# A change to a kernel

A Trainium2 kernel in raw Bass. Each change is traced through the code before it is run; then its result is given, and at the end why.

## The inputs

The reference program's inputs, by name, type and shape:

~~~text
x: float32 [32, 128, 256]
ctx_1024: float32 [32, 128, 256]
g_xattn: float32 [1]
g_ffn: float32 [1]
L0_xattn_Wi: float32 [256, 256]
L0_xattn_bi: float32 [256]
L0_xattn_Wg: float32 [256, 256]
L0_xattn_bg: float32 [256]
L0_xattn_A: float32 [256, 256]
L0_xattn_Bm: float32 [256, 256]
L0_xattn_Wo: float32 [256, 256]
L0_xattn_bo: float32 [256]
L0_xattn_decay: float32 [1, 16, 1]
L0_ffn_W1: float32 [1024, 256]
L0_ffn_b1: float32 [1024]
L0_ffn_W2: float32 [256, 1024]
L0_ffn_b2: float32 [256]
~~~

## The kernel

This version passes the check below. Parts that the changes do not touch are left out, as marked.

~~~python
import concourse.bass as bass
from concourse import mybir
from contextlib import ExitStack
def build(nc, x_in, ctx_in, wsq_in, w1_in, w2_in, cols_in, rows_in, out):
    f32 = mybir.dt.float32
    f32r = mybir.dt.float32r
    f16 = mybir.dt.float16
    bf16 = mybir.dt.bfloat16
    i32 = mybir.dt.int32
    ALU = mybir.AluOpType
    ACT = mybir.ActivationFunctionType
    AX = mybir.AxisListType
    P = 128
    NC, _, TILES, D = x_in.shape
    K = D // P
    B = ctx_in.shape[3]
    T = ctx_in.shape[4]
    N = B * T
    F = w1_in.shape[2] // P
    PAIRS = F // 2
    LN_EPS, Q_EPS = 1e-5, 1e-5
    STATE_SCALE = 2.0 ** 4
    OUT_SCALE = 2.0 ** 12
    NORM_SCALE = 2.0 ** 10
    WEIGHT_TOP = 2.0 ** 8
    HIDDEN_TOP = 2.0 ** 13
    HIDDEN_BOUND = float(D)
    assert K == 2 and T * B * K <= 512 and TILES * P == N and F % 2 == 0 and NC % 2 == 0
    C_BI, C_BG, C_DECAY, C_B1 = 0, K, 2 * K, 3 * K
    C_GX, C_GF = 3 * K + F, 3 * K + F + 1
    NCOLS = 3 * K + F + 2
    WI, WG, BM, WA, WO = range(5)
    ctx = ExitStack()
    with ctx:
        def sb(name, shape, dt=f32):
            return ctx.enter_context(nc.sbuf_tensor(name, shape, dt))
        def sem(name):
            return ctx.enter_context(nc.semaphore(name))
        wsq = [sb(f"wsq{n}", [P, K, D]) for n in range(5)]
        wi_hi, wi_lo = sb("wi_hi", [P, K, D], f32r), sb("wi_lo", [P, K, D], f32r)
        wg_hi, wg_lo = sb("wg_hi", [P, K, D], f32r), sb("wg_lo", [P, K, D], f32r)
        bm_hi, bm_lo = sb("bm_hi", [P, K, D], f32r), sb("bm_lo", [P, K, D], f32r)
        aw_hi, aw_lo = sb("aw_hi", [P, K, D], f32r), sb("aw_lo", [P, K, D], f32r)
        scaled = {n: sb(f"scaled_{n}", [P, K, D]) for n in ("a", "bm", "aw", "wo")}
        a_hi, a_lo = sb("a_hi", [P, K, D], f16), sb("a_lo", [P, K, D], f16)
        wo_hi, wo_lo = sb("wo_hi", [P, K, D], f16), sb("wo_lo", [P, K, D], f16)
        w1_raw, w2_raw = sb("w1_raw", [P, K, F * P]), sb("w2_raw", [P, F, D])
        w1_q, w2_q = sb("w1_q", [P, K, F * P], bf16), sb("w2_q", [P, F, D], bf16)
        below = sb("below", [P, F * D // 4])
        w_abs, unused = sb("w_abs", [P, 2 * F, D]), sb("unused", [P, 1])
        cols = sb("cols", [P, NCOLS])
        rows = sb("rows", [P, 2, D])
        bo_g, b2_g = sb("bo_g", [P, D]), sb("b2_g", [P, D])
        b1_s = sb("b1_s", [P, F])
        ident = sb("ident", [P, P])
        ones = sb("ones", [P, P])
        idle = sb("idle", [P, D], bf16)
        minus_half, eps = sb("minus_half", [P, TILES]), sb("eps", [P, TILES])
        mx = sb("mx", [P, 3])
        mx_t = sb("mx_t", [3, 1])
        mx_d = sb("mx_d", [3, 3])
        top = sb("top", [P, 3])
        pow2 = sb("pow2", [P, 3])
        inv = sb("inv", [P, 3])
        sc = sb("sc", [P, 8])
        S_A, S_CH, I_CH, S_WO, S_W1, S_H = (sc[:, n:n + 1] for n in range(6))
        gates = sb("gates", [P, 2])
        gate_sc = sb("gate_sc", [P, 2])
        gsum = sb("gsum", [P, 2 * F])
        gpart = sb("gpart", [P, 2])
        thr = sb("thr", [P, 2])
        thr_n = sb("thr_n", [P, 2])
        x_norm = sb("x_norm", [P, 2, TILES, D])
        x_res = sb("x_res", [P, 2, TILES, D])
        cx = sb("cx", [P, 2, K, B, T])
        cx2 = sb("cx2", [P, K, B, T])
        keep = sb("keep", [P, K, B, T])
# ... lines 78 to 83 left out
        inp = sb("inp", [P, K, N])
# ... lines 85 to 87 left out
        gate = sb("gate", [P, 2, K, N])
# ... lines 89 to 103 left out
        def bank(name):
            return ctx.enter_context(nc.psum_tensor(name, [P, 512], f32))
# ... lines 106 to 108 left out
        y_ps, att_ps = bank("y_ps"), bank("att_ps")
        cols_in_s, rows_in_s = sem("cols_in_s"), sem("rows_in_s")
        wsq_in_s = [sem(f"wsq_in{n}") for n in range(5)]
        w1_in_s, w2_in_s = sem("w1_in_s"), sem("w2_in_s")
# ... lines 113 to 118 left out
        dve_prep = sem("dve_prep")
        act_prep = sem("act_prep")
        pool_prep = sem("pool_prep")
        pe_prep = sem("pe_prep")
# ... lines 123 to 137 left out
        def number(q):
            return 2 * q[0] + q[1] if isinstance(q[0], int) else q[0] * 2 + q[1]
        def plus(q, d):
            return (q[0], q[1] + d)
        def upto(q, per=1, k=None):
            return number(q) * per + (per if k is None else k)
        def landed(q):
            return q[0] * 16 + (q[1] // 2 + 1) * 16
        def exists(q):
            return not isinstance(q[0], int) or 0 <= q[1] < NC
        HEAD, TAIL = 4, 4
        BODIES = NC + 2
        TURNS = (BODIES - HEAD - TAIL) // 2
        def run(eng, body):
            for n in range(HEAD):
                body((0, n))
            with eng.Fori(0, TURNS) as i:
                for u in range(2):
                    body((i, HEAD + u))
            for n in range(BODIES - TAIL, BODIES):
                body((0, n))
        def stages(c):
            if not isinstance(c[0], int):
                return plus(c, 2), plus(c, 1), c, plus(c, -1), plus(c, -2)
            return tuple(plus(c, d) if exists(plus(c, d)) else None for d in (2, 1, 0, -1, -2))
        TERNARY_AT = {(0, 6): (0,), (0, 7): (1,), (1, 0): (2,), (1, 1): (3,), (1, 3): (4,), (1, 5): (5,),
                      (1, 6): (6,), (1, 7): (7,)}
        HIDDEN_SLOTS = (0, 1, 2, 4)
        def quarter(w, n):
            size = F * D // QUARTERS
            return w[:, :, :].rearrange("p k n -> p (k n)")[:, n * size:(n + 1) * size]
        def step_cols(j):
            return slice(j * B, (j + 1) * B)
        QUARTERS = 4
        PREP = ["zero", "keep", "mx", "mx_t", "mx_d", "bound", "top", "inv", "s_a", "sc", "gates_out",
                "gpart", "gmean", "thr", "thr_n"]
        PREP += [f"{step}{n}" for n in range(2 * QUARTERS) for step in ("below", "sign")]
        done = {name: n + 1 for n, name in enumerate(PREP)}
        PPREP = ["wi", "wg", "a", "bm", "aw", "wo"]
        pdone = {name: n + 1 for n, name in enumerate(PPREP)}
        APREP = ["gates", "wi", "wg", "a", "bm", "aw", "wo", "sums"]
        APREP += [f"w1_q{n}" for n in range(QUARTERS)]
        adone = {name: n + 1 for n, name in enumerate(APREP)}
        block = ctx.enter_context(nc.Block())
        @block.sync
        def _(sp):
            def load_norm(q):
                if exists(plus(q, -2)):
                    sp.wait_ge(xh1_set, upto(plus(q, -2)))
                    sp.wait_ge(squared, upto(plus(q, -2)))
                sp.dma_start(x_norm[:, q[1] % 2, :, :], x_in[number(q)]).then_inc(x_norm_in[q[1] % 2], 16)
                sp.dma_start(cx[:, q[1] % 2, :, :, :], ctx_in[number(q)]).then_inc(cx_in[q[1] % 2], 16)
            load_norm((0, 0))
            for n in (WA, WG, BM):
                sp.dma_start(wsq[n][:, :, :], wsq_in[n]).then_inc(wsq_in_s[n], 16)
            load_norm((0, 1))
            sp.dma_start(rows[:, :, :], rows_in).then_inc(rows_in_s, 16)
            sp.dma_start(w1_raw[:, :, :], w1_in).then_inc(w1_in_s, 16)
            sp.dma_start(w2_raw[:, :, :], w2_in).then_inc(w2_in_s, 16)
            def store(q):
                sp.wait_ge(y_set, upto(q))
                sp.dma_start(out[number(q)], y[:, q[1] % 2, :, :]).then_inc(stored[q[1] % 2], 16)
            def body(c):
                norm, project, chain, attend, ffn = stages(c)
                if norm:
                    load_norm(norm)
                if chain:
                    if exists(plus(chain, -2)):
                        sp.wait_ge(x_bo_set, upto(plus(chain, -2)))
                    sp.dma_start(x_res[:, c[1] % 2, :, :], x_in[number(chain)]).then_inc(x_res_in[c[1] % 2], 16)
                if exists(plus(c, -3)):
                    store(plus(c, -3))
# ... lines 210 to 214 left out
        def _(pool):
            nc.gpsimd.memset(idle[:, :], 0.0).then_inc(idle_set, 1)
            nc.gpsimd.memset(ident[:, :], 0.0).then_inc(const_set, 1)
            nc.gpsimd.memset(ones[:, :], 1.0).then_inc(const_set, 1)
            nc.gpsimd.memset(minus_half[:, :], -0.5)
            nc.gpsimd.memset(eps[:, :], LN_EPS).then_inc(const_set, 1)
            nc.gpsimd.memset(state[:, 1, :, N - B:N], 0.0).then_inc(const_set, 1)
            pool.wait_ge(const_set, 4)
            nc.gpsimd.affine_select(out=ident[:, :], in_=ident[:, :], compare_op=ALU.not_equal, fill=1.0,
                                    base=0, pattern=[[-1, P]], channel_multiplier=1).then_inc(const_set, 1)
            def rstd1_of(q):
                pool.wait_ge(mean1, upto(q))
                nc.gpsimd.tensor_tensor(ve1[:, :], mv1[:, :, 1], eps[:, :], ALU.add).then_inc(vare1, 1)
                pool.wait_ge(vare1, upto(q))
                if exists(plus(q, -1)):
                    pool.wait_ge(xh1_set, upto(plus(q, -1)))
                nc.gpsimd.tensor_tensor(rs1[:, :], ve1[:, :], minus_half[:, :], ALU.pow).then_inc(rstd1, 1)
            def low(name, whole, high, part):
                pool.wait_ge(act_prep, adone[name])
                high = high[:, :, :] if high.dtype == f16 else high[:, :, :].bitcast(f32)
                nc.gpsimd.tensor_tensor(part[:, :, :], whole[:, :, :], high, ALU.subtract).then_inc(pool_prep, 1)
            rstd1_of((0, 0))
            low("wi", wsq[WI], wi_hi, wi_lo)
            low("wg", wsq[WG], wg_hi, wg_lo)
            rstd1_of((0, 1))
            low("a", scaled["a"], a_hi, a_lo)
            low("bm", scaled["bm"], bm_hi, bm_lo)
            low("aw", scaled["aw"], aw_hi, aw_lo)
            low("wo", scaled["wo"], wo_hi, wo_lo)
            def body(c):
                norm, project, chain, attend, ffn = stages(c)
                if attend:
                    pool.wait_ge(x_res_in[attend[1] % 2], landed(attend))
                    if isinstance(c[0], int) and c[1] == 1:
                        pool.wait_ge(dve_prep, done["gates_out"])
                    if exists(plus(attend, -1)):
                        pool.wait_ge(x1_set, upto(plus(attend, -1)))
                    nc.gpsimd.tensor_tensor(x_bo[:, :, :], x_res[:, attend[1] % 2, :, :],
                                            bo_g[:, :].unsqueeze(1).to_broadcast([P, TILES, D]), ALU.add).then_inc(x_bo_set, 1)
                if norm:
                    rstd1_of(norm)
                if attend:
                    pool.wait_ge(mean2, upto(attend))
                    nc.gpsimd.tensor_tensor(ve2[:, :], mv2[:, :, 1], eps[:, :], ALU.add).then_inc(vare2, 1)
                    pool.wait_ge(vare2, upto(attend))
                    nc.gpsimd.tensor_tensor(rs2[:, :], ve2[:, :], minus_half[:, :], ALU.pow).then_inc(rstd2, 1)
                    if exists(plus(attend, -2)):
                        pool.wait_ge(y_set, upto(plus(attend, -2)))
                    nc.gpsimd.tensor_tensor(x1_b2[:, attend[1] % 2, :, :], x1[:, :, :],
                                            b2_g[:, :].unsqueeze(1).to_broadcast([P, TILES, D]), ALU.add).then_inc(x1_b2_set, 1)
            run(pool, body)
        @block.scalar
        def _(act):
            act.dma_start(wsq[WI][:, :, :], wsq_in[WI]).then_inc(wsq_in_s[WI], 16)
            act.dma_start(cols[:, :], cols_in).then_inc(cols_in_s, 16)
            act.dma_start(wsq[WO][:, :, :], wsq_in[WO]).then_inc(wsq_in_s[WO], 16)
            act.wait_ge(const_set, 4)
            nc.scalar.activation(unused[:, :], ones[:, 0:1], ACT.Sigmoid)
            act.wait_ge(cols_in_s, 16)
            nc.scalar.activation(gates[:, :], cols[:, C_GX:C_GX + 2], ACT.Tanh).then_inc(act_prep, 1)
            def square(q):
                act.wait_ge(cx_in[q[1] % 2], landed(q))
                if exists(plus(q, -1)):
                    act.wait_ge(r_set, upto(plus(q, -1)))
                nc.scalar.activation(cx2[:, :, :, :], cx[:, q[1] % 2, :, :, :], ACT.Square).then_inc(squared, 1)
            square((0, 0))
            act.wait_ge(wsq_in_s[WI], 16)
            nc.scalar.copy(wi_hi[:, :, :], wsq[WI][:, :, :]).then_inc(act_prep, 1)
            act.wait_ge(wsq_in_s[WG], 16)
            nc.scalar.copy(wg_hi[:, :, :], wsq[WG][:, :, :]).then_inc(act_prep, 1)
            def ret_high(q):
                act.wait_ge(ret_set, upto(q))
                nc.scalar.copy(ret_hi[:, :, :], ret[:, :, :]).then_inc(ret_hi_set, 1)
            def inp_out(q):
                act.wait_ge(inp_sum, upto(q))
                for m in range(K):
                    last = nc.scalar.activation(inp[:, m, :], inp_ps[:, m * N:(m + 1) * N], ACT.Identity,
                                                bias=cols[:, C_BI + m:C_BI + m + 1])
                last.then_inc(inp_set, 1)
                act.wait_ge(inp_set, upto(q))
                nc.scalar.copy(inp_hi[:, :, :], inp[:, :, :]).then_inc(inp_hi_set, 1)
            def gate_out(q):
                act.wait_ge(gate_sum, upto(q))
                for m in range(K):
                    last = nc.scalar.activation(gate[:, q[1] % 2, m, :], ret_ps[:, m * N:(m + 1) * N], ACT.Sigmoid,
                                                bias=cols[:, C_BG + m:C_BG + m + 1])
                last.then_inc(gate_set, 1)
            def rest_high(q):
                act.wait_ge(rest_set, upto(q))
                nc.scalar.copy(rest_hi[:, :, :], rest[:, :, :]).then_inc(rest_hi_set, 1)
            def state_high(q):
                act.wait_ge(state_set, upto(q, T))
                nc.scalar.mul(s_hi[:, :, :], state[:, q[1] % 2, :, :], OUT_SCALE).then_inc(s_hi_set, 1)
            def normed_high(q):
                act.wait_ge(xh2_t, upto(q))
                nc.scalar.mul(xt_hi[:, q[1] % 2, :, :], att_ps[:, :].rearrange("p (k n) -> p k n", k=K), NORM_SCALE).then_inc(xt_hi_set, 1)
            def hidden(q, p):
                act.wait_ge(hid_sum, upto(q, PAIRS, p + 1))
                if p >= 2:
                    act.wait_ge(h_lo_set, upto(q, PAIRS, p - 1))
                elif exists(plus(q, -1)):
                    act.wait_ge(h_lo_set, upto(plus(q, -1), PAIRS, PAIRS + p - 1))
                for u in range(2):
                    last = nc.scalar.activation(hid[:, p % 2, u, :], hid_ps[p % 2][:, u * N:(u + 1) * N], ACT.Relu,
                                                bias=b1_s[:, 2 * p + u:2 * p + u + 1])
                last.then_inc(hid_set, 1)
            def hidden_high(q, p):
                act.wait_ge(hid_set, upto(q, PAIRS, p + 1))
                nc.scalar.copy(h_hi[:, 2 * p:2 * p + 2, :], hid[:, p % 2, :, :]).then_inc(h_hi_set, 1)
            def tanh_step(q, j):
                act.wait_ge(step_sum, upto(q, T, j + 1))
                nc.scalar.activation(state[:, q[1] % 2, :, step_cols(j)],
                                     pre_ps[q[1] % 2][:, :].rearrange("p (k n) -> p k n", k=K)[:, :, step_cols(j)],
                                     ACT.Tanh, scale=I_CH).then_inc(state_set, 1)
            def block_sums(lo, hi):
                for n in range(lo, hi):
                    w = (w1_raw[:, :, :].rearrange("p k n -> p (k n)") if n < F else
                         w2_raw[:, :, :].rearrange("p f n -> p (f n)"))
                    act.wait_ge(w1_in_s if n < F else w2_in_s, 16)
                    last = nc.scalar.activation(w_abs[:, n, :], w[:, n % F * D:(n % F + 1) * D], ACT.Abs,
                                                accum_out=gsum[:, n:n + 1])
                return last
            def scaled_and_high(name, high, weight, by):
                act.wait_ge(wsq_in_s[weight], 16)
                nc.scalar.mul(scaled[name][:, :, :], wsq[weight][:, :, :], by)
                nc.scalar.mul(high[:, :, :], wsq[weight][:, :, :], by).then_inc(act_prep, 1)
            ret_high((0, 0))
            square((0, 1))
            inp_out((0, 0))
            block_sums(0, F)
            act.wait_ge(dve_prep, done["s_a"])
            scaled_and_high("a", a_hi, WA, S_A)
            act.wait_ge(dve_prep, done["sc"])
            scaled_and_high("bm", bm_hi, BM, S_CH)
            scaled_and_high("aw", aw_hi, WA, S_CH)
            gate_out((0, 0))
            rest_high((0, 0))
            def body(c):
                norm, project, chain, attend, ffn = stages(c)
                peeled = c[1] if isinstance(c[0], int) else None
                if attend:
                    state_high(attend)
                for j in range(T):
                    if chain:
                        tanh_step(chain, j)
                    if j == 1 and project:
                        ret_high(project)
                    if j in HIDDEN_SLOTS and ffn:
                        hidden(ffn, HIDDEN_SLOTS.index(j))
                        hidden_high(ffn, HIDDEN_SLOTS.index(j))
                    if j == 3 and project:
                        inp_out(project)
                    if j == 5:
                        if project:
                            gate_out(project)
                        if norm:
                            square(norm)
                    if j == 6:
                        if project:
                            rest_high(project)
                        if attend:
                            normed_high(attend)
                    if peeled == 0:
                        if j == 0:
                            scaled_and_high("wo", wo_hi, WO, S_WO)
                        if j < 4:
                            last = block_sums(F + j * F // 4, F + (j + 1) * F // 4)
                            if j == 3:
                                last.then_inc(act_prep, 1)
                    for n in TERNARY_AT.get((peeled, j), ()):
                        if n < QUARTERS:
                            act.wait_ge(dve_prep, done[f"sign{n}"])
                            nc.scalar.mul(quarter(w1_q, n), quarter(w1_raw, n), S_W1).then_inc(act_prep, 1)
            run(act, body)
        @block.vector
        def _(dve):
            def prep(name, ins):
                ins.then_inc(dve_prep, 1)
                dve.wait_ge(dve_prep, done[name])
            def norm_stats(q):
                dve.wait_ge(x_norm_in[q[1] % 2], landed(q))
                for t in range(TILES):
                    last = nc.vector.bn_stats(st1[:, t, :], x_norm[:, q[1] % 2, t, :])
                last.then_inc(stats1, 1)
                dve.wait_ge(stats1, upto(q))
            def norm_mean(q):
                for t in range(TILES):
                    last = nc.vector.bn_aggr(mv1[:, t, :], st1[:, t, :])
                last.then_inc(mean1, 1)
            def norm_apply(q):
                dve.wait_ge(rstd1, upto(q))
                if exists(plus(q, -1)):
                    dve.wait_ge(xh1_t, upto(plus(q, -1)))
                for t in range(TILES):
                    last = nc.vector.tensor_scalar(xh1[:, t, :], x_norm[:, q[1] % 2, t, :], mv1[:, t, 0:1],
                                                   rs1[:, t:t + 1], ALU.subtract, ALU.mult)
                last.then_inc(xh1_set, 1)
            def scan(q):
                dve.wait_ge(squared, upto(q))
                if exists(plus(q, -1)):
                    for k in range(K):
                        last = nc.vector.scalar_tensor_tensor(
                            out=cx2[:, k, :, 0], in0=r[:, k, :, T - 1], scalar=cols[:, C_DECAY + k:C_DECAY + k + 1],
                            in1=cx2[:, k, :, 0], op0=ALU.mult, op1=ALU.add)
                    last.then_inc(r_first, 1)
                    dve.wait_ge(r_first, upto(plus(q, -1)))
                nc.vector.tensor_tensor_scan(r[:, :, :, :].rearrange("p k b t -> p (k b t)"),
                                             keep[:, :, :, :].rearrange("p k b t -> p (k b t)"),
                                             cx2[:, :, :, :].rearrange("p k b t -> p (k b t)"),
                                             0.0, ALU.mult, ALU.add).then_inc(r_set, 1)
            def retain(q):
                dve.wait_ge(xh1_t, upto(q))
                dve.wait_ge(r_set, upto(q))
                nc.vector.tensor_tensor(ret[:, :, :].rearrange("p k (t b) -> p k t b", t=T),
                                        ret_ps[:, :].rearrange("p (k t b) -> p k t b", k=K, t=T),
                                        r[:, :, :, :].rearrange("p k b t -> p k t b"), ALU.mult).then_inc(ret_set, 1)
            def ret_low(q):
                dve.wait_ge(ret_hi_set, upto(q))
                nc.vector.tensor_tensor(ret_lo[:, :, :], ret[:, :, :], ret_hi[:, :, :].bitcast(f32),
                                        ALU.subtract).then_inc(ret_lo_set, 1)
            def inp_low(q):
                dve.wait_ge(inp_hi_set, upto(q))
                nc.vector.tensor_tensor(inp_lo[:, :, :], inp[:, :, :], inp_hi[:, :, :].bitcast(f32),
                                        ALU.subtract).then_inc(inp_lo_set, 1)
            def rest_all(q):
                dve.wait_ge(gate_set, upto(q))
                nc.vector.scalar_tensor_tensor(out=rest[:, :, :], in0=gate[:, q[1] % 2, :, :], scalar=1.0,
                                               in1=inp[:, :, :], op0=ALU.subtract, op1=ALU.mult,
                                               reverse0=True).then_inc(rest_set, 1)
            def rest_low(q):
                dve.wait_ge(rest_hi_set, upto(q))
                nc.vector.tensor_tensor(rest_lo[:, :, :], rest[:, :, :], rest_hi[:, :, :].bitcast(f32),
                                        ALU.subtract).then_inc(rest_lo_set, 1)
# ... lines 448 to 466 left out
            def state_low(q):
                dve.wait_ge(s_hi_set, upto(q))
                nc.vector.scalar_tensor_tensor(out=s_lo[:, :, :], in0=state[:, q[1] % 2, :, :], scalar=OUT_SCALE,
                                               in1=s_hi[:, :, :], op0=ALU.mult, op1=ALU.subtract).then_inc(s_lo_set, 1)
            def residual(q):
                dve.wait_ge(x_bo_set, upto(q))
                if exists(plus(q, -1)):
                    dve.wait_ge(x1_b2_set, upto(plus(q, -1)))
                dve.wait_ge(att_sum, upto(q))
                nc.vector.scalar_tensor_tensor(out=x1[:, :, :], in0=att_ps[:, :].rearrange("p (t d) -> p t d", t=TILES),
                                               scalar=gate_sc[:, 0:1], in1=x_bo[:, :, :],
                                               op0=ALU.mult, op1=ALU.add).then_inc(x1_set, 1)
            def x1_stats(q):
                dve.wait_ge(x1_set, upto(q))
                for t in range(TILES):
                    last = nc.vector.bn_stats(st2[:, t, :], x1[:, t, :])
                last.then_inc(stats2, 1)
                dve.wait_ge(stats2, upto(q))
            def x1_mean(q):
                for t in range(TILES):
                    last = nc.vector.bn_aggr(mv2[:, t, :], st2[:, t, :])
                last.then_inc(mean2, 1)
            def x1_apply(q):
                dve.wait_ge(rstd2, upto(q))
                for t in range(TILES):
                    last = nc.vector.tensor_scalar(xh2[:, t, :], x1[:, t, :], mv2[:, t, 0:1], rs2[:, t:t + 1],
                                                   ALU.subtract, ALU.mult)
                last.then_inc(xh2_set, 1)
            def normed_low(q):
                dve.wait_ge(xt_hi_set, upto(q))
                nc.vector.scalar_tensor_tensor(out=xt_lo[:, q[1] % 2, :, :], in0=att_ps[:, :].rearrange("p (k n) -> p k n", k=K),
                                               scalar=NORM_SCALE, in1=xt_hi[:, q[1] % 2, :, :],
                                               op0=ALU.mult, op1=ALU.subtract).then_inc(xt_lo_set, 1)
            def hidden_low(q, p):
                dve.wait_ge(h_hi_set, upto(q, PAIRS, p + 1))
                nc.vector.tensor_tensor(h_lo[:, 2 * p:2 * p + 2, :], hid[:, p % 2, :, :],
                                        h_hi[:, 2 * p:2 * p + 2, :], ALU.subtract).then_inc(h_lo_set, 1)
            def finish(q):
                dve.wait_ge(x1_b2_set, upto(q))
                if exists(plus(q, -2)):
                    dve.wait_ge(stored[q[1] % 2], landed(plus(q, -2)))
                dve.wait_ge(y_sum, upto(q))
                nc.vector.scalar_tensor_tensor(out=y[:, q[1] % 2, :, :], in0=y_ps[:, :].rearrange("p (t d) -> p t d", t=TILES),
                                               scalar=gate_sc[:, 1:2], in1=x1_b2[:, q[1] % 2, :, :],
                                               op0=ALU.mult, op1=ALU.add).then_inc(y_set, 1)
            prep("zero", nc.vector.memset(keep[:, :, :, :], 0.0))
            norm_stats((0, 0))
            norm_mean((0, 0))
            dve.wait_ge(cols_in_s, 16)
            for k in range(K):
                last = nc.vector.tensor_scalar(keep[:, k, :, 1:T], keep[:, k, :, 1:T],
                                               cols[:, C_DECAY + k:C_DECAY + k + 1], None, ALU.add)
            prep("keep", last)
            scan((0, 0))
            norm_apply((0, 0))
            retain((0, 0))
            dve.wait_ge(wsq_in_s[WA], 16)
            nc.vector.tensor_reduce(mx[:, 0:1], wsq[WA][:, :, :], AX.XY, ALU.max, apply_absolute_value=True)
            dve.wait_ge(cols_in_s, 16)
            nc.vector.tensor_reduce(mx[:, 2:3], cols[:, C_B1:C_B1 + F], AX.X, ALU.max, apply_absolute_value=True)
            dve.wait_ge(wsq_in_s[WO], 16)
            prep("mx", nc.vector.tensor_reduce(mx[:, 1:2], wsq[WO][:, :, :], AX.XY, ALU.max, apply_absolute_value=True))
            ret_low((0, 0))
            dve.wait_ge(pe_prep, 1)
            prep("mx_t", nc.vector.tensor_reduce(mx_t[:, :], att_ps[0:3, 0:P], AX.X, ALU.max))
            prep("mx_d", nc.vector.tensor_scalar(mx_d[:, :], ident[0:3, 0:3], mx_t[:, :], None, ALU.mult))
            norm_stats((0, 1))
            norm_mean((0, 1))
            dve.wait_ge(pe_prep, 2)
            nc.vector.tensor_scalar(top[:, 0:2], y_ps[:, 0:2], 2.0 ** -60, None, ALU.max)
            prep("bound", nc.vector.tensor_scalar(top[:, 2:3], y_ps[:, 2:3], HIDDEN_BOUND, None, ALU.add))
            prep("top", nc.vector.tensor_scalar(pow2[:, :].bitcast(i32), top[:, :].bitcast(i32), 0x7F800000, None,
                                                ALU.bitwise_and))
            prep("inv", nc.vector.reciprocal(inv[:, :], pow2[:, :]))
            prep("s_a", nc.vector.tensor_scalar(S_A, inv[:, 0:1], WEIGHT_TOP, None, ALU.mult))
            nc.vector.tensor_scalar(S_CH, inv[:, 0:1], WEIGHT_TOP * STATE_SCALE, None, ALU.mult)
            nc.vector.tensor_scalar(I_CH, pow2[:, 0:1], 1.0 / (WEIGHT_TOP * STATE_SCALE), None, ALU.mult)
            nc.vector.tensor_scalar(S_WO, inv[:, 1:2], WEIGHT_TOP, None, ALU.mult)
            nc.vector.tensor_scalar(S_W1, inv[:, 2:3], HIDDEN_TOP / NORM_SCALE, None, ALU.mult)
            prep("sc", nc.vector.tensor_scalar(S_H, inv[:, 2:3], HIDDEN_TOP, None, ALU.mult))
            inp_low((0, 0))
            dve.wait_ge(act_prep, adone["gates"])
            nc.vector.tensor_scalar(gate_sc[:, 0:1], pow2[:, 1:2], 1.0 / (WEIGHT_TOP * OUT_SCALE), gates[:, 0:1],
                                    ALU.mult, ALU.mult)
            nc.vector.tensor_scalar(gate_sc[:, 1:2], pow2[:, 2:3], 1.0 / HIDDEN_TOP, gates[:, 1:2], ALU.mult, ALU.mult)
            nc.vector.tensor_scalar(b1_s[:, :], cols[:, C_B1:C_B1 + F], S_H, None, ALU.mult)
            dve.wait_ge(rows_in_s, 16)
            nc.vector.tensor_scalar(b2_g[:, :], rows[:, 1, :], gates[:, 1:2], None, ALU.mult)
            prep("gates_out", nc.vector.tensor_scalar(bo_g[:, :], rows[:, 0, :], gates[:, 0:1], None, ALU.mult))
            norm_apply((0, 1))
            rest_all((0, 0))
            scan((0, 1))
            rest_low((0, 0))
            def block_sums_of_partition():
                dve.wait_ge(act_prep, adone["sums"])
                prep("gpart", nc.vector.tensor_reduce(gpart[:, :], gsum[:, :].rearrange("p (w f) -> p w f", w=2),
                                                                  AX.X, ALU.add))
            def threshold():
                dve.wait_ge(pe_prep, 3)
                prep("gmean", nc.vector.tensor_scalar(thr[:, :], y_ps[:, 0:2], 1.0 / (F * P * D), Q_EPS,
                                                      ALU.mult, ALU.add))
                prep("thr", nc.vector.tensor_scalar(thr[:, :], thr[:, :], 0.5, None, ALU.mult))
                prep("thr_n", nc.vector.tensor_scalar(thr_n[:, :], thr[:, :], -1.0, None, ALU.mult))
            def ternary(n):
                w, piece = n // QUARTERS, n % QUARTERS
                raw = quarter((w1_raw, w2_raw)[w], piece)
                prep(f"below{n}", nc.vector.tensor_scalar(below[:, :], raw, thr_n[:, w:w + 1], None, ALU.is_lt))
                prep(f"sign{n}", nc.vector.scalar_tensor_tensor(out=raw if w == 0 else quarter(w2_q, piece), in0=raw,
                                                                scalar=thr[:, w:w + 1], in1=below[:, :],
                                                                op0=ALU.is_gt, op1=ALU.subtract))
            def body(c):
                norm, project, chain, attend, ffn = stages(c)
                peeled = c[1] if isinstance(c[0], int) else None
                for j in range(T):
# ... lines 581 to 625 left out
                            rest_low(project)
                        if attend:
                            normed_low(attend)
                        if ffn:
                            finish(ffn)
                    if peeled == 0:
                        if j == 4:
                            block_sums_of_partition()
                        if j == 5:
                            threshold()
                    for n in TERNARY_AT.get((peeled, j), ()):
                        ternary(n)
            run(dve, body)
        @block.tensor
        def _(pe):
            def parts(out_of, w_hi, w_lo, v_hi, v_lo, start=True, stop=True, blocks=range(K)):
                for m in blocks:
                    cut = slice(m * P, (m + 1) * P)
                    terms = [(w, v, k) for k in range(K) for w, v in ((w_hi, v_hi), (w_hi, v_lo), (w_lo, v_hi))]
                    for n, (w, v, k) in enumerate(terms):
                        last = nc.tensor.matmul(out_of(m), w[:, k, cut], v[:, k, :],
                                                start=start and n == 0 and (m == 0 or stop),
                                                stop=stop and n == len(terms) - 1,
                                                skip_group_check=not stop or not start)
                return last
            def normed_t(q):
                pe.wait_ge(xh1_set, upto(q))
                for t in range(TILES):
                    for k in range(K):
                        last = nc.tensor.transpose(ret_ps[:, k * N + t * P:k * N + (t + 1) * P],
                                                   xh1[:, t, k * P:(k + 1) * P], ident[:, :])
                last.then_inc(xh1_t, 1)
            def inp_product(q):
                pe.wait_ge(ret_lo_set, upto(q))
                parts(lambda m: inp_ps[:, m * N:(m + 1) * N], wi_hi, wi_lo, ret_hi, ret_lo).then_inc(inp_sum, 1)
            def gate_product(q):
                pe.wait_ge(inp_lo_set, upto(q))
                parts(lambda m: ret_ps[:, m * N:(m + 1) * N], wg_hi, wg_lo, inp_hi, inp_lo).then_inc(gate_sum, 1)
            def from_inp(q, m):
                if m == 0 and exists(plus(q, -2)):
                    pe.wait_ge(state_set, upto(plus(q, -2), T))
                parts(lambda m: pre_ps[q[1] % 2][:, m * N:(m + 1) * N], bm_hi, bm_lo, inp_hi, inp_lo,
                      start=True, stop=False, blocks=(m,))
            def from_rest(q):
                pe.wait_ge(rest_lo_set, upto(q))
                parts(lambda m: pre_ps[q[1] % 2][:, m * N:(m + 1) * N], aw_hi, aw_lo, rest_hi, rest_lo,
                      start=False, stop=False)
            def step(q, j):
                pe.wait_ge(m_hi_set, upto(q, T, j + 1))
                for m in range(K):
                    for k in range(K):
# ... lines 677 to 687 left out
            def output_product(q, t):
                if t == 0:
                    pe.wait_ge(s_lo_set, upto(q))
                cut = slice(t * P, (t + 1) * P)
                terms = [(s, w, k) for k in range(K) for s, w in ((s_hi, wo_hi), (s_hi, wo_lo), (s_lo, wo_hi))]
# ... lines 693 to 697 left out
            def x1_t(q):
                pe.wait_ge(xh2_set, upto(q))
                for t in range(TILES):
                    for k in range(K):
                        last = nc.tensor.transpose(att_ps[:, k * N + t * P:k * N + (t + 1) * P],
                                                   xh2[:, t, k * P:(k + 1) * P], ident[:, :])
                last.then_inc(xh2_t, 1)
            def hidden_product(q, p):
                if p == 0:
                    pe.wait_ge(xt_lo_set, upto(q))
                if p >= 2:
                    pe.wait_ge(hid_set, upto(q, PAIRS, p - 1))
                elif exists(plus(q, -1)):
                    pe.wait_ge(hid_set, upto(plus(q, -1), PAIRS, PAIRS + p - 1))
                par = q[1] % 2
                for u in range(2):
# ... lines 714 to 719 left out
            def y_product(q, f):
                if f == 0 and exists(plus(q, -1)):
                    pe.wait_ge(y_set, upto(plus(q, -1)))
                pe.wait_ge(h_lo_set, upto(q, PAIRS, f // 2 + 1))
                for t in range(TILES):
                    for h in (h_hi, h_lo):
                        last = nc.tensor.matmul(y_ps[:, t * D:(t + 1) * D], h[:, f, t * P:(t + 1) * P], w2_q[:, f, :],
                                                start=f == 0 and t == 0 and h is h_hi,
                                                stop=f == F - 1 and h is h_lo, skip_group_check=True)
                if f == F - 1:
                    last.then_inc(y_sum, 1)
            def keep_warm(n):
                for _ in range(n):
                    nc.tensor.matmul(hid_ps[1][:, 0:D], idle[:, 0:P], idle[:, :], start=True, stop=True)
            WARM = {"start": 38, "normed": 16, "mx": 4, "inp": 8, "top": 8, "gate": 8, "bm": 6}
            WARM_STEP = (4, 4)
            pe.wait_ge(idle_set, 1)
            keep_warm(WARM["start"])
            pe.wait_ge(const_set, 5)
            normed_t((0, 0))
            keep_warm(WARM["normed"])
            pe.wait_ge(dve_prep, done["mx"])
            nc.tensor.transpose(att_ps[0:3, 0:P], mx[:, :], ident[:, :]).then_inc(pe_prep, 1)
            keep_warm(WARM["mx"])
            pe.wait_ge(pool_prep, pdone["wi"])
            inp_product((0, 0))
            keep_warm(WARM["inp"])
            pe.wait_ge(dve_prep, done["mx_d"])
            nc.tensor.matmul(y_ps[:, 0:3], ones[0:3, :], mx_d[:, :], start=True, stop=True).then_inc(pe_prep, 1)
            keep_warm(WARM["top"])
            pe.wait_ge(pool_prep, pdone["wg"])
            gate_product((0, 0))
            keep_warm(WARM["gate"])
            pe.wait_ge(pool_prep, pdone["bm"])
            from_inp((0, 0), 0)
            from_inp((0, 0), 1)
            keep_warm(WARM["bm"])
            pe.wait_ge(pool_prep, pdone["aw"])
            from_rest((0, 0))
            def body(c):
                norm, project, chain, attend, ffn = stages(c)
                peeled = c[1] if isinstance(c[0], int) else None
                for j in range(T):
                    if chain:
                        step(chain, j)
                    if ffn and j < PAIRS:
                        if peeled == 2 and j == 0:
                            pe.wait_ge(act_prep, adone[f"w1_q{QUARTERS - 1}"])
                        hidden_product(ffn, j)
                    if j == 0 and project:
                        normed_t(project)
                    if j < TILES and attend:
                        if peeled == 1 and j == 0:
                            pe.wait_ge(pool_prep, pdone["wo"])
                        output_product(attend, j)
                    if j == 2 and project:
                        inp_product(project)
                    if j == 4 and project:
                        gate_product(project)
                    if ffn:
                        if peeled == 2 and j == 3:
                            pe.wait_ge(dve_prep, done[f"sign{2 * QUARTERS - 1}"])
                        for f in {3: (0, 1), 4: (2,), 5: (3, 4, 5), 6: (6, 7)}.get(j, ()):
                            y_product(ffn, f)
                    if j == 5 and attend:
                        x1_t(attend)
                    if project:
                        if j == 6:
                            from_inp(project, 0)
                        if j == 7:
                            from_inp(project, 1)
                            from_rest(project)
                    if peeled == 0 and j == 4:
                        pe.wait_ge(dve_prep, done["gpart"])
                        nc.tensor.matmul(y_ps[:, 0:2], ones[:, :], gpart[:, :], start=True,
                                         stop=True).then_inc(pe_prep, 1)
                    if peeled in (0, 1):
                        keep_warm(WARM_STEP[peeled])
            run(pe, body)
def kernel(x, ctx_1024, g_xattn, g_ffn, L0_xattn_Wi, L0_xattn_bi, L0_xattn_Wg, L0_xattn_bg, L0_xattn_A,
# ... lines 800 to 803 left out
    P, T = 128, 8
    x, ctx = np.asarray(x), np.asarray(ctx_1024)
    B, S, D = x.shape
    NC, K, TILES = S // T, D // P, T * B // P
    STEPS = T // TILES
    def lhs_t(w):
        t = np.asarray(w).T
        return np.ascontiguousarray(t.reshape(t.shape[0] // P, P, t.shape[1]).transpose(1, 0, 2))
    def column(v):
        return np.asarray(v).reshape(-1, P).T
    decay = np.repeat(np.asarray(L0_xattn_decay).reshape(-1), D // L0_xattn_decay.shape[1])
    gates = np.broadcast_to(np.concatenate([np.asarray(g_xattn), np.asarray(g_ffn)])[None, :], (P, 2))
# ... lines 816 to 827 left out
    args = [nc.dram_tensor(n, a.shape, mybir.dt.from_np(a.dtype), kind="ExternalInput").ap() for n, a in arrays.items()]
    args.append(nc.dram_tensor("y_out", (NC, P, TILES, D), mybir.dt.float32, kind="ExternalOutput").ap())
# ... lines 830 to 833 left out
~~~

## The check

Each version is built for the chip and then run in the instruction-level simulator with its race detector on. The run must end, and the outputs must be finite and agree with the reference within bounds. A version can fail by a data race, a semaphore race, a deadlock, NaN or inf, wrong values, a read of memory that it has not written, or a refusal by the build. The simulator fills memory that was never written with NaN and refuses most reads of bytes that still belong to an earlier tile.

## Change 1, to the kernel above

~~~diff
--- before.py
+++ after.py
@@ -41,13 +41,12 @@
         wg_hi, wg_lo = sb("wg_hi", [P, K, D], f32r), sb("wg_lo", [P, K, D], f32r)
         bm_hi, bm_lo = sb("bm_hi", [P, K, D], f32r), sb("bm_lo", [P, K, D], f32r)
         aw_hi, aw_lo = sb("aw_hi", [P, K, D], f32r), sb("aw_lo", [P, K, D], f32r)
-        scaled = {n: sb(f"scaled_{n}", [P, K, D]) for n in ("a", "bm", "aw", "wo")}
         a_hi, a_lo = sb("a_hi", [P, K, D], f16), sb("a_lo", [P, K, D], f16)
         wo_hi, wo_lo = sb("wo_hi", [P, K, D], f16), sb("wo_lo", [P, K, D], f16)
         w1_raw, w2_raw = sb("w1_raw", [P, K, F * P]), sb("w2_raw", [P, F, D])
         w1_q, w2_q = sb("w1_q", [P, K, F * P], bf16), sb("w2_q", [P, F, D], bf16)
         below = sb("below", [P, F * D // 4])
-        w_abs, unused = sb("w_abs", [P, 2 * F, D]), sb("unused", [P, 1])
+        w_abs, unused = sb("w_abs", [P, 4, F * D // 2]), sb("unused", [P, 1])
         cols = sb("cols", [P, NCOLS])
         rows = sb("rows", [P, 2, D])
         bo_g, b2_g = sb("bo_g", [P, D]), sb("b2_g", [P, D])
@@ -66,7 +65,7 @@
         S_A, S_CH, I_CH, S_WO, S_W1, S_H = (sc[:, n:n + 1] for n in range(6))
         gates = sb("gates", [P, 2])
         gate_sc = sb("gate_sc", [P, 2])
-        gsum = sb("gsum", [P, 2 * F])
+        gsum = sb("gsum", [P, 4])
         gpart = sb("gpart", [P, 2])
         thr = sb("thr", [P, 2])
         thr_n = sb("thr_n", [P, 2])
@@ -160,8 +159,8 @@
             if not isinstance(c[0], int):
                 return plus(c, 2), plus(c, 1), c, plus(c, -1), plus(c, -2)
             return tuple(plus(c, d) if exists(plus(c, d)) else None for d in (2, 1, 0, -1, -2))
-        TERNARY_AT = {(0, 6): (0,), (0, 7): (1,), (1, 0): (2,), (1, 1): (3,), (1, 3): (4,), (1, 5): (5,),
-                      (1, 6): (6,), (1, 7): (7,)}
+        TERNARY_AT = {(0, 4): (0,), (0, 5): (1,), (0, 6): (2,), (0, 7): (3,), (1, 0): (4,), (1, 2): (5,),
+                      (1, 4): (6,), (1, 6): (7,)}
         HIDDEN_SLOTS = (0, 1, 2, 4)
         def quarter(w, n):
             size = F * D // QUARTERS
@@ -169,13 +168,13 @@
         def step_cols(j):
             return slice(j * B, (j + 1) * B)
         QUARTERS = 4
-        PREP = ["zero", "keep", "mx", "mx_t", "mx_d", "bound", "top", "inv", "s_a", "sc", "gates_out",
+        PREP = ["zero", "keep", "mx", "mx_t", "mx_d", "bound", "top", "inv", "s_a", "sc", "aw_lo", "gates_out",
                 "gpart", "gmean", "thr", "thr_n"]
         PREP += [f"{step}{n}" for n in range(2 * QUARTERS) for step in ("below", "sign")]
         done = {name: n + 1 for n, name in enumerate(PREP)}
-        PPREP = ["wi", "wg", "a", "bm", "aw", "wo"]
+        PPREP = ["wi", "wg", "a", "bm", "wo"]
         pdone = {name: n + 1 for n, name in enumerate(PPREP)}
-        APREP = ["gates", "wi", "wg", "a", "bm", "aw", "wo", "sums"]
+        APREP = ["gates", "wi", "wg", "a", "bm", "aw", "sums", "wo"]
         APREP += [f"w1_q{n}" for n in range(QUARTERS)]
         adone = {name: n + 1 for n, name in enumerate(APREP)}
         block = ctx.enter_context(nc.Block())
@@ -229,18 +228,22 @@
                 if exists(plus(q, -1)):
                     pool.wait_ge(xh1_set, upto(plus(q, -1)))
                 nc.gpsimd.tensor_tensor(rs1[:, :], ve1[:, :], minus_half[:, :], ALU.pow).then_inc(rstd1, 1)
-            def low(name, whole, high, part):
+            def low(name, weight, high, part, by=None):
                 pool.wait_ge(act_prep, adone[name])
                 high = high[:, :, :] if high.dtype == f16 else high[:, :, :].bitcast(f32)
-                nc.gpsimd.tensor_tensor(part[:, :, :], whole[:, :, :], high, ALU.subtract).then_inc(pool_prep, 1)
+                if by is None:
+                    last = nc.gpsimd.tensor_tensor(part[:, :, :], wsq[weight][:, :, :], high, ALU.subtract)
+                else:
+                    last = nc.gpsimd.scalar_tensor_tensor(out=part[:, :, :], in0=wsq[weight][:, :, :], scalar=by,
+                                                          in1=high, op0=ALU.mult, op1=ALU.subtract)
+                last.then_inc(pool_prep, 1)
             rstd1_of((0, 0))
-            low("wi", wsq[WI], wi_hi, wi_lo)
-            low("wg", wsq[WG], wg_hi, wg_lo)
+            low("wi", WI, wi_hi, wi_lo)
+            low("wg", WG, wg_hi, wg_lo)
             rstd1_of((0, 1))
-            low("a", scaled["a"], a_hi, a_lo)
-            low("bm", scaled["bm"], bm_hi, bm_lo)
-            low("aw", scaled["aw"], aw_hi, aw_lo)
-            low("wo", scaled["wo"], wo_hi, wo_lo)
+            low("a", WA, a_hi, a_lo, S_A)
+            low("bm", BM, bm_hi, bm_lo, S_CH)
+            low("wo", WO, wo_hi, wo_lo, S_WO)
             def body(c):
                 norm, project, chain, attend, ffn = stages(c)
                 if attend:
@@ -326,29 +329,28 @@
                 nc.scalar.activation(state[:, q[1] % 2, :, step_cols(j)],
                                      pre_ps[q[1] % 2][:, :].rearrange("p (k n) -> p k n", k=K)[:, :, step_cols(j)],
                                      ACT.Tanh, scale=I_CH).then_inc(state_set, 1)
-            def block_sums(lo, hi):
-                for n in range(lo, hi):
-                    w = (w1_raw[:, :, :].rearrange("p k n -> p (k n)") if n < F else
-                         w2_raw[:, :, :].rearrange("p f n -> p (f n)"))
-                    act.wait_ge(w1_in_s if n < F else w2_in_s, 16)
-                    last = nc.scalar.activation(w_abs[:, n, :], w[:, n % F * D:(n % F + 1) * D], ACT.Abs,
-                                                accum_out=gsum[:, n:n + 1])
-                return last
-            def scaled_and_high(name, high, weight, by):
+            def half_sum(n):
+                w = (w1_raw[:, :, :].rearrange("p k n -> p (k n)") if n < 2 else
+                     w2_raw[:, :, :].rearrange("p f n -> p (f n)"))
+                act.wait_ge(w1_in_s if n < 2 else w2_in_s, 16)
+                size = F * D // 2
+                return nc.scalar.activation(w_abs[:, n, :], w[:, n % 2 * size:(n % 2 + 1) * size], ACT.Abs,
+                                            accum_out=gsum[:, n:n + 1])
+            def scaled_high(high, weight, by):
                 act.wait_ge(wsq_in_s[weight], 16)
-                nc.scalar.mul(scaled[name][:, :, :], wsq[weight][:, :, :], by)
                 nc.scalar.mul(high[:, :, :], wsq[weight][:, :, :], by).then_inc(act_prep, 1)
             ret_high((0, 0))
             square((0, 1))
+            act.wait_ge(dve_prep, done["s_a"])
+            scaled_high(a_hi, WA, S_A)
             inp_out((0, 0))
-            block_sums(0, F)
-            act.wait_ge(dve_prep, done["s_a"])
-            scaled_and_high("a", a_hi, WA, S_A)
             act.wait_ge(dve_prep, done["sc"])
-            scaled_and_high("bm", bm_hi, BM, S_CH)
-            scaled_and_high("aw", aw_hi, WA, S_CH)
+            scaled_high(bm_hi, BM, S_CH)
+            scaled_high(aw_hi, WA, S_CH)
             gate_out((0, 0))
             rest_high((0, 0))
+            half_sum(0)
+            half_sum(1)
             def body(c):
                 norm, project, chain, attend, ffn = stages(c)
                 peeled = c[1] if isinstance(c[0], int) else None
@@ -376,11 +378,11 @@
                             normed_high(attend)
                     if peeled == 0:
                         if j == 0:
-                            scaled_and_high("wo", wo_hi, WO, S_WO)
-                        if j < 4:
-                            last = block_sums(F + j * F // 4, F + (j + 1) * F // 4)
-                            if j == 3:
-                                last.then_inc(act_prep, 1)
+                            half_sum(2)
+                        if j == 1:
+                            half_sum(3).then_inc(act_prep, 1)
+                        if j == 2:
+                            scaled_high(wo_hi, WO, S_WO)
                     for n in TERNARY_AT.get((peeled, j), ()):
                         if n < QUARTERS:
                             act.wait_ge(dve_prep, done[f"sign{n}"])
@@ -519,19 +521,16 @@
             prep("keep", last)
             scan((0, 0))
             norm_apply((0, 0))
-            retain((0, 0))
+            nc.vector.tensor_reduce(mx[:, 2:3], cols[:, C_B1:C_B1 + F], AX.X, ALU.max, apply_absolute_value=True)
             dve.wait_ge(wsq_in_s[WA], 16)
             nc.vector.tensor_reduce(mx[:, 0:1], wsq[WA][:, :, :], AX.XY, ALU.max, apply_absolute_value=True)
-            dve.wait_ge(cols_in_s, 16)
-            nc.vector.tensor_reduce(mx[:, 2:3], cols[:, C_B1:C_B1 + F], AX.X, ALU.max, apply_absolute_value=True)
             dve.wait_ge(wsq_in_s[WO], 16)
             prep("mx", nc.vector.tensor_reduce(mx[:, 1:2], wsq[WO][:, :, :], AX.XY, ALU.max, apply_absolute_value=True))
-            ret_low((0, 0))
+            retain((0, 0))
             dve.wait_ge(pe_prep, 1)
             prep("mx_t", nc.vector.tensor_reduce(mx_t[:, :], att_ps[0:3, 0:P], AX.X, ALU.max))
             prep("mx_d", nc.vector.tensor_scalar(mx_d[:, :], ident[0:3, 0:3], mx_t[:, :], None, ALU.mult))
-            norm_stats((0, 1))
-            norm_mean((0, 1))
+            ret_low((0, 0))
             dve.wait_ge(pe_prep, 2)
             nc.vector.tensor_scalar(top[:, 0:2], y_ps[:, 0:2], 2.0 ** -60, None, ALU.max)
             prep("bound", nc.vector.tensor_scalar(top[:, 2:3], y_ps[:, 2:3], HIDDEN_BOUND, None, ALU.add))
@@ -544,7 +543,13 @@
             nc.vector.tensor_scalar(S_WO, inv[:, 1:2], WEIGHT_TOP, None, ALU.mult)
             nc.vector.tensor_scalar(S_W1, inv[:, 2:3], HIDDEN_TOP / NORM_SCALE, None, ALU.mult)
             prep("sc", nc.vector.tensor_scalar(S_H, inv[:, 2:3], HIDDEN_TOP, None, ALU.mult))
+            norm_stats((0, 1))
+            norm_mean((0, 1))
             inp_low((0, 0))
+            dve.wait_ge(act_prep, adone["aw"])
+            prep("aw_lo", nc.vector.scalar_tensor_tensor(out=aw_lo[:, :, :], in0=wsq[WA][:, :, :], scalar=S_CH,
+                                                         in1=aw_hi[:, :, :].bitcast(f32), op0=ALU.mult,
+                                                         op1=ALU.subtract))
             dve.wait_ge(act_prep, adone["gates"])
             nc.vector.tensor_scalar(gate_sc[:, 0:1], pow2[:, 1:2], 1.0 / (WEIGHT_TOP * OUT_SCALE), gates[:, 0:1],
                                     ALU.mult, ALU.mult)
@@ -557,9 +562,9 @@
             rest_all((0, 0))
             scan((0, 1))
             rest_low((0, 0))
-            def block_sums_of_partition():
+            def sums_of_partition():
                 dve.wait_ge(act_prep, adone["sums"])
-                prep("gpart", nc.vector.tensor_reduce(gpart[:, :], gsum[:, :].rearrange("p (w f) -> p w f", w=2),
+                prep("gpart", nc.vector.tensor_reduce(gpart[:, :], gsum[:, :].rearrange("p (w h) -> p w h", w=2),
                                                                   AX.X, ALU.add))
             def threshold():
                 dve.wait_ge(pe_prep, 3)
@@ -629,9 +634,9 @@
                         if ffn:
                             finish(ffn)
                     if peeled == 0:
-                        if j == 4:
-                            block_sums_of_partition()
-                        if j == 5:
+                        if j == 2:
+                            sums_of_partition()
+                        if j == 3:
                             threshold()
                     for n in TERNARY_AT.get((peeled, j), ()):
                         ternary(n)
@@ -731,30 +736,28 @@
             def keep_warm(n):
                 for _ in range(n):
                     nc.tensor.matmul(hid_ps[1][:, 0:D], idle[:, 0:P], idle[:, :], start=True, stop=True)
-            WARM = {"start": 38, "normed": 16, "mx": 4, "inp": 8, "top": 8, "gate": 8, "bm": 6}
+            WARM = {"start": 38, "mx": 6, "top": 4, "inp": 16, "bm": 8}
             WARM_STEP = (4, 4)
             pe.wait_ge(idle_set, 1)
             keep_warm(WARM["start"])
             pe.wait_ge(const_set, 5)
             normed_t((0, 0))
-            keep_warm(WARM["normed"])
             pe.wait_ge(dve_prep, done["mx"])
             nc.tensor.transpose(att_ps[0:3, 0:P], mx[:, :], ident[:, :]).then_inc(pe_prep, 1)
             keep_warm(WARM["mx"])
+            pe.wait_ge(dve_prep, done["mx_d"])
+            nc.tensor.matmul(y_ps[:, 0:3], ones[0:3, :], mx_d[:, :], start=True, stop=True).then_inc(pe_prep, 1)
+            keep_warm(WARM["top"])
             pe.wait_ge(pool_prep, pdone["wi"])
             inp_product((0, 0))
             keep_warm(WARM["inp"])
-            pe.wait_ge(dve_prep, done["mx_d"])
-            nc.tensor.matmul(y_ps[:, 0:3], ones[0:3, :], mx_d[:, :], start=True, stop=True).then_inc(pe_prep, 1)
-            keep_warm(WARM["top"])
             pe.wait_ge(pool_prep, pdone["wg"])
             gate_product((0, 0))
-            keep_warm(WARM["gate"])
             pe.wait_ge(pool_prep, pdone["bm"])
             from_inp((0, 0), 0)
             from_inp((0, 0), 1)
             keep_warm(WARM["bm"])
-            pe.wait_ge(pool_prep, pdone["aw"])
+            pe.wait_ge(dve_prep, done["aw_lo"])
             from_rest((0, 0))
             def body(c):
                 norm, project, chain, attend, ffn = stages(c)
@@ -789,7 +792,7 @@
                         if j == 7:
                             from_inp(project, 1)
                             from_rest(project)
-                    if peeled == 0 and j == 4:
+                    if peeled == 0 and j == 2:
                         pe.wait_ge(dve_prep, done["gpart"])
                         nc.tensor.matmul(y_ps[:, 0:2], ones[:, :], gpart[:, :], start=True,
                                          stop=True).then_inc(pe_prep, 1)
~~~

### Trace

1. The hunks, in diff order.
 - Allocation: `scaled` is gone; `w_abs` becomes `[P, 4, F*D//2]` and `gsum` becomes `[P, 4]`.
 - `TERNARY_AT`: pieces 0 to 3 move to body (0,0) slots 4 to 7, and pieces 4 to 7 to body (0,1) slots 0, 2, 4, 6.
 - Name lists: `PREP` gains `aw_lo`, `PPREP` loses `aw`, and `APREP` swaps `sums` and `wo`.
 - Pool: `low` reads `wsq` directly, with `scalar_tensor_tensor` for a, bm and wo.
 - Scalar: `half_sum` replaces `block_sums`; `scaled_high` writes only the high part; the prologue is reordered and wo moves to slot 2.
 - Vector prologue: `retain`, `ret_low`, `norm_stats` and `norm_mean` move, and `aw_lo` is new.
 - Vector body: gpart moves to slot 2 and the threshold to slot 3.
 - Tensor: the top matmul goes ahead of `inp_product`, `from_rest` waits on `aw_lo`, the gpart matmul moves to slot 2, and warm counts change.

2. Sizes. `HIDDEN_SLOTS` has four entries, so PAIRS = 4 and F = 8; K == 2 gives D = 256. The old `w_abs` had 16*256 = 4096 elements, and the new one has 4*1024 = 4096. `w1_raw` flattens to 2*1024 = 2048, as does `w2_raw` at 8*256. The slices 0:1024 and 1024:2048 fit, and n = 0..3 fills all of `gsum`. The reduction `(w h)` with w=2 pairs columns 0,1 for w1 and 2,3 for w2, so each weight's total is preserved. SBUF use falls.

3. Do the ACT counts match? The issue order is gates 1, wi 2, wg 3, a 4, bm 5, aw 6, then sums 7 from `half_sum(3).then_inc` at slot 1, wo 8 at slot 2, and w1_q0..3 = 9..12 at slots 4..7. `APREP` lists exactly this. `half_sum(0)` to `half_sum(2)` do not increment, but the ACT queue is strict FIFO by the Trainium skill (TensorE: Matmul & The Clock Gate), and the counted instruction is the last one.

4. DVE counts: zero 1, keep 2, mx 3, mx_t 4, mx_d 5, bound 6, top 7, inv 8, s_a 9, sc 10, aw_lo 11, gates_out 12, gpart 13, gmean 14, thr 15, thr_n 16, below0 17, sign0 18, up to sign7 at 32. The issue order agrees. Pool: wi 1, wg 2, a 3, bm 4, wo 5; no remaining wait names `pdone["aw"]`.

5. Who orders the scale columns for Pool? `low("a", ..., S_A)` waits `act_prep >= 4`. ACT issued that activation after `dve_prep >= done["s_a"]`, and S_A's writer carries that increment. S_CH precedes the "sc" instruction on DVE; ACT waits for sc before bm, and Pool waits for bm = 5. S_WO likewise precedes sc, and Pool waits for wo = 8. These chains also cover the `wsq_in_s` waits, because `scaled_high` waits for the weight DMA first. The reads are ordered.

6. Low-part arithmetic: `wsq*S - high` replaces `scaled - high`. The scale comes from `pow2`, the exponent bits of `top`, its reciprocal and power-of-two constants, so the multiplication is a power of two. The values match. DVE's `aw_lo` waits `adone["aw"]`, which covers `aw_hi`; S_CH is separated by the waits after sc.

7. Is `nc.gpsimd.scalar_tensor_tensor` legal? Operands are SBUF `[P, K, D]` f32, a `[P, 1]` f32 scalar, and f16 or an f32 view; the outputs are f16 or f32r. No PSUM is touched, so the GpSimd prohibition is not met. Every other Pool arithmetic instruction printed is `tensor_tensor`, even for `add eps` and `pow`. The Trainium skill does not say whether Pool accepts the three-operand form. This remains an open build risk without a line showing a refusal.

8. Prologue cycle? DVE issues mx, then `retain` waits `xh1_t`; PE's `normed_t((0,0))` needs `const_set` and `xh1_set`, both earlier. PE then waits mx and transposes, giving pe_prep 1. DVE makes mx_d, and PE's `y_ps[:, 0:3]` matmul gives 2. `ret_low` before it waits for `ret_high`, ACT's first wait after wg, fed by `retain`. After `square((0,1))` ACT waits s_a, which needs pe_prep 2, and PE gives this before `inp_product`. ACT then serves `inp_out`, DVE `inp_low` follows, and ACT's bm and aw need only sc. Then `aw_lo` is made while PE waits Pool bm. Pool's `rstd1_of((0,1))` needs `norm_mean((0,1))`, issued before `inp_low` and dependent on no later Pool work. No cycle.

9. Moved statistics and the removed wait. `mv1` is rewritten by `norm_mean((0,1))`; Pool's read for (0,0) is finished because `norm_apply((0,0))` waited on `rstd1`. The second `cols_in_s` wait is gone, but the one ahead of keep still covers the mx[:, 2:3] reduction.

10. PSUM. `ret_ps` is overwritten by `gate_product`, which waits `inp_lo_set` and so comes after `retain`. `y_ps[:, 0:3]` is read by "bound" and the instruction before it; the next write of `y_ps` waits gpart = 13. DVE reads it for gmean after pe_prep 3, and `y_product` comes only after PE waits sign7. `att_ps` is read by mx_t before any `output_product`. No bank has an unordered pair here.

11. Body (0,0), slot 2: can PE's wait for gpart block its producer? PE has issued steps 0, 1, 2 and `inp_product` ahead of it. ACT reaches `half_sum(3)` at slot 1 after tanh steps 0, 1 and `ret_high`. DVE issues gpart at the end of slot 2. A cycle would need DVE to demand a PE slot 3 product by then. DVE's middle slots are left out; the printed PE and ACT order gives no such demand.

12. Ternary pieces: thr_n is ready at slot 3, before piece 0 at slot 4. `sign0` overwrites `w1_raw` in place; DVE had waited sums = 7, by which the abs readers had finished. ACT's w1_q0 waits sign0 and stands after `tanh_step(4)`. At slot 5 the ACT wait follows `gate_out` and `square`. The last w1 piece ends in body 0; PE waits w1_q3 in body 2. Piece 7 ends at (1,6), before PE's wait for sign7 in body 2, slot 3. In the loop `peeled` is None and none of these paths runs.

13. Does wo at slot 2 close a loop through Pool? Pool's `low("wo")` now holds Pool until ACT's slot 2 ends, and only then comes `rstd1_of((0,2))`. If DVE waited on that rstd1 in slot 0 or 1, it could withhold the operand of step 2, and ACT would not reach wo. The position of `norm_apply(norm)` is in the omitted body. The printed facts only require it before PE's `normed_t` in the next body, and `square(norm)` stands at slot 5, so a late position fits. PE's own wo wait is in body 1. This stays a possibility without support.

14. Weighing. Counts, shapes, scale ordering, PSUM reuse and prologue dependencies close. The riskiest new access is Pool's read of S_A, closed by `pool.wait_ge(act_prep, adone[name])` behind ACT's wait for s_a. What remains is builder acceptance of the Pool instruction (H) and, less likely, the omitted slot position (D). The forecast is a pass, with those reservations.

Verdict before the run: it passes the check (chance of passing: 64 in 100).

### Result

The version was refused by the build.

~~~text
ValueError: I-191: Engine Pool is invalid for TensorScalarPtr instruction. Must be DVE. A scalar_tensor_tensor runs only on the Vector engine (DVE), and the compiler refuses the program. Use nc.vector.scalar_tensor_tensor
  line 833, in kernel: build(nc, *args)
  line 213, in build: @block.gpsimd
  line 244, in _: low("a", WA, a_hi, a_lo, S_A)
  line 237, in low: last = nc.gpsimd.scalar_tensor_tensor(out=part[:, :, :], in0=wsq[weight][:, :, :], scalar=by,
~~~

## Trying a fix

Step 7 left this open as a build risk: the message refuses the Pool `scalar_tensor_tensor` at line 237, reached from `low("a", ..., S_A)` at line 244. The same branch serves bm and wo, so all three belong on Vector, beside `aw_lo`.

~~~diff
--- before.py
+++ after.py
@@ -169,9 +169,9 @@
             return slice(j * B, (j + 1) * B)
         QUARTERS = 4
-        PREP = ["zero", "keep", "mx", "mx_t", "mx_d", "bound", "top", "inv", "s_a", "sc", "aw_lo", "gates_out",
-                "gpart", "gmean", "thr", "thr_n"]
+        PREP = ["zero", "keep", "mx", "mx_t", "mx_d", "bound", "top", "inv", "s_a", "sc", "a_lo", "bm_lo", "aw_lo",
+                "gates_out", "gpart", "gmean", "thr", "thr_n", "wo_lo"]
         PREP += [f"{step}{n}" for n in range(2 * QUARTERS) for step in ("below", "sign")]
         done = {name: n + 1 for n, name in enumerate(PREP)}
-        PPREP = ["wi", "wg", "a", "bm", "wo"]
+        PPREP = ["wi", "wg"]
         pdone = {name: n + 1 for n, name in enumerate(PPREP)}
         APREP = ["gates", "wi", "wg", "a", "bm", "aw", "sums", "wo"]
@@ -229,20 +229,12 @@
                     pool.wait_ge(xh1_set, upto(plus(q, -1)))
                 nc.gpsimd.tensor_tensor(rs1[:, :], ve1[:, :], minus_half[:, :], ALU.pow).then_inc(rstd1, 1)
-            def low(name, weight, high, part, by=None):
+            def low(name, weight, high, part):
                 pool.wait_ge(act_prep, adone[name])
-                high = high[:, :, :] if high.dtype == f16 else high[:, :, :].bitcast(f32)
-                if by is None:
-                    last = nc.gpsimd.tensor_tensor(part[:, :, :], wsq[weight][:, :, :], high, ALU.subtract)
-                else:
-                    last = nc.gpsimd.scalar_tensor_tensor(out=part[:, :, :], in0=wsq[weight][:, :, :], scalar=by,
-                                                          in1=high, op0=ALU.mult, op1=ALU.subtract)
-                last.then_inc(pool_prep, 1)
+                nc.gpsimd.tensor_tensor(part[:, :, :], wsq[weight][:, :, :], high[:, :, :].bitcast(f32),
+                                        ALU.subtract).then_inc(pool_prep, 1)
             rstd1_of((0, 0))
             low("wi", WI, wi_hi, wi_lo)
             low("wg", WG, wg_hi, wg_lo)
             rstd1_of((0, 1))
-            low("a", WA, a_hi, a_lo, S_A)
-            low("bm", BM, bm_hi, bm_lo, S_CH)
-            low("wo", WO, wo_hi, wo_lo, S_WO)
             def body(c):
                 norm, project, chain, attend, ffn = stages(c)
@@ -547,8 +539,12 @@
             norm_mean((0, 1))
             inp_low((0, 0))
-            dve.wait_ge(act_prep, adone["aw"])
-            prep("aw_lo", nc.vector.scalar_tensor_tensor(out=aw_lo[:, :, :], in0=wsq[WA][:, :, :], scalar=S_CH,
-                                                         in1=aw_hi[:, :, :].bitcast(f32), op0=ALU.mult,
-                                                         op1=ALU.subtract))
+            def scaled_low(name, weight, high, part, by):
+                dve.wait_ge(act_prep, adone[name])
+                high = high[:, :, :] if high.dtype == f16 else high[:, :, :].bitcast(f32)
+                prep(f"{name}_lo", nc.vector.scalar_tensor_tensor(out=part[:, :, :], in0=wsq[weight][:, :, :], scalar=by,
+                                                                  in1=high, op0=ALU.mult, op1=ALU.subtract))
+            scaled_low("a", WA, a_hi, a_lo, S_A)
+            scaled_low("bm", BM, bm_hi, bm_lo, S_CH)
+            scaled_low("aw", WA, aw_hi, aw_lo, S_CH)
             dve.wait_ge(act_prep, adone["gates"])
             nc.vector.tensor_scalar(gate_sc[:, 0:1], pow2[:, 1:2], 1.0 / (WEIGHT_TOP * OUT_SCALE), gates[:, 0:1],
@@ -639,4 +635,5 @@
                         if j == 3:
                             threshold()
+                            scaled_low("wo", WO, wo_hi, wo_lo, S_WO)
                     for n in TERNARY_AT.get((peeled, j), ()):
                         ternary(n)
@@ -754,5 +751,5 @@
             pe.wait_ge(pool_prep, pdone["wg"])
             gate_product((0, 0))
-            pe.wait_ge(pool_prep, pdone["bm"])
+            pe.wait_ge(dve_prep, done["bm_lo"])
             from_inp((0, 0), 0)
             from_inp((0, 0), 1)
@@ -774,5 +771,5 @@
                     if j < TILES and attend:
                         if peeled == 1 and j == 0:
-                            pe.wait_ge(pool_prep, pdone["wo"])
+                            pe.wait_ge(dve_prep, done["wo_lo"])
                         output_product(attend, j)
                     if j == 2 and project:
~~~

All scaled low parts now use the Vector form that the build accepts. `a_lo` to `aw_lo` count 11 to 13, and `wo_lo` counts 19, after `thr_n` and before `below0`. ACT reaches their high parts without needing those Vector results. PE's waits for `bm_lo` and `wo_lo` replace Pool's. The remaining risks are a wait in the left-out Vector slots and a fault hidden by the refusal; a pass is likelier. Chance of passing: 84 in 100.

The patched version passed the check.

The run confirms that the build accepts the Vector form for a, bm and wo; the patched version was not run on a chip. The patch cures the fault for the check, but gives up forming these three low parts on Pool beside Vector's work. The forecast's "without needing those Vector results" holds for the high parts of a, bm and aw. For wo it holds only of its own result, `wo_lo`: `wo_hi` follows `tanh_step(chain, 0)`, which needs `a_lo`, `bm_lo` and `aw_lo`.

## Why change 1 failed

The deciding rule comes from the build's message: a `scalar_tensor_tensor` runs only on the Vector engine, wherever its operands lie. Before the change ACT did the scaling into `scaled`, so Pool had only a two-input subtract to do, a `tensor_tensor` that the build accepts. The calls for `wi` and `wg` kept that form.

On a chip. The build refuses this version, so no program exists and nothing reaches a chip.

The trace in hindsight. Step 7 picked out the right call, checked memory, shape and dtype, and left the engine question as "an open build risk". Step 14 then weighed that risk below a pass, and that forecast was wrong. Operands that lie in memory an engine can reach do not show that the engine accepts the operation. In the printed passing code every `scalar_tensor_tensor` is called on `nc.vector`, while Pool scaled nothing: ACT filled `scaled` and Pool only subtracted. That detour through a separate buffer, removed by the change, was the sign to weigh. It is a hint and not a proof, since the rule itself stands in the message.

Steps 3 and 4 recount the failing version's lists correctly. Step 13's suspected loop through Pool was not tested by the passing run: the patched version takes the wo subtract off Pool, so Pool no longer waits there for ACT's slot 2.

To carry over. When a change moves an operation to GpSimd by fusing a scale into a subtract, check that the engine takes that instruction form, apart from whether it can reach the operands. `scalar_tensor_tensor` is accepted on the Vector engine only.
